# A change to a kernel

A Trainium2 kernel in raw Bass for eight cores. Each change is traced through the code before it is run; then its result is given, and at the end why.

## The inputs

From the reference program:

~~~python
kernel_name = 'mk_recurrent_d1_jaxref_2048_bf96e6'
def setup_inputs(seed: int = 0):
    np.random.seed(seed)
    _w = jnp.asarray
    def _L0_attn_setup():
        import jax, jax.numpy as jnp
        import numpy as np
        NUM_HEADS = 16
        ROPE_BASE = 10000.0
        def build_rope_cache(seq_len, n_elem):
            theta = 1.0 / ROPE_BASE ** (jnp.arange(0, n_elem, 2, dtype=jnp.float32) / n_elem)
            idx_theta = jnp.outer(jnp.arange(seq_len, dtype=jnp.float32), theta)
            return jnp.stack([jnp.cos(idx_theta), jnp.sin(idx_theta)], axis=-1)
        def apply_rope(x, rope):
            B, H, T, D = x.shape
            xt = x.transpose(0, 2, 1, 3)
            xs = xt.reshape(B, T, H, D // 2, 2)
            rc = rope[:T].reshape(1, T, 1, D // 2, 2)
            cos, sin = (rc[..., 0], rc[..., 1])
            x0, x1 = (xs[..., 0], xs[..., 1])
            out = jnp.stack([x0 * cos - x1 * sin, x1 * cos + x0 * sin], axis=-1)
            return out.reshape(B, T, H, D).transpose(0, 2, 1, 3)
        key = jax.random.key(seed)
        k1, k2, k3 = jax.random.split(key, 3)
        B, T, C = (2, 2048, 2048)
        x = jax.random.normal(k1, (B, T, C), dtype=jnp.float32)
        w_atten = jax.random.normal(k2, (3 * C, C), dtype=jnp.float32) * (1.0 / np.sqrt(C))
        w_proj = jax.random.normal(k3, (C, C), dtype=jnp.float32) * (1.0 / np.sqrt(C))
        return {'x': x, 'w_atten': w_atten, 'w_proj': w_proj}
    _L0_attn_in = _L0_attn_setup()
    def _L0_ffn_setup():
        import jax, jax.numpy as jnp
        import numpy as np
        def _sparsify_2to4(h):
            B, S, I = h.shape
            g = h.reshape(B, S, I // 4, 4)
            a = jnp.abs(g)
            _, idx = jax.lax.top_k(a, 2)
            pos = jnp.arange(4)
            mask = (pos == idx[..., 0:1]) | (pos == idx[..., 1:2])
            return (g * mask.astype(g.dtype)).reshape(B, S, I)
        key = jax.random.key(seed)
        k1, k2, k3, k4 = jax.random.split(key, 4)
        B, S, H, I = (4, 2048, 2048, 8192)
        x = jax.random.normal(k1, (B, S, H), dtype=jnp.float32)
        w_gate = jax.random.normal(k2, (H, I), dtype=jnp.float32) / np.sqrt(H)
        w_up = jax.random.normal(k3, (H, I), dtype=jnp.float32) / np.sqrt(H)
        w_down = jax.random.normal(k4, (I, H), dtype=jnp.float32) / np.sqrt(I)
        return {'x': x, 'w_gate': w_gate, 'w_up': w_up, 'w_down': w_down}
    _L0_ffn_in = _L0_ffn_setup()
    _d = {
        "L0_attn_x": _L0_attn_in["x"],
        "L0_attn_w_atten": _L0_attn_in["w_atten"],
        "L0_attn_w_proj": _L0_attn_in["w_proj"],
        "L0_ffn_w_gate": _L0_ffn_in["w_gate"],
        "L0_ffn_w_up": _L0_ffn_in["w_up"],
        "L0_ffn_w_down": _L0_ffn_in["w_down"],
    }
    _x0 = _d["L0_attn_x"]
    _d["L0_attn_x"] = jax.random.normal(jax.random.fold_in(jax.random.key(seed), 1), (4, 2048, 2048), dtype=_x0.dtype)
    del _x0
    return _d
~~~

## The kernel

This version passes the check below. Parts that the changes do not touch are left out, as marked.

~~~python
import numpy as np
import ml_dtypes
from contextlib import ExitStack
import concourse.bass as bass
import concourse.mybir as mybir
from concourse.bass_utils import run_bass_kernel_spmd
F32 = mybir.dt.float32
BF16 = mybir.dt.bfloat16
ALU = mybir.AluOpType
AF = mybir.ActivationFunctionType
B, T, C, H, D, I = 4, 2048, 2048, 16, 128, 8192
NF = C // 128
NG = H // 2
NGB = I // 512
NGU = 8 * NGB
NA = 6 * NG
NFP = 4
NPIECE = NA + 16 + NGU + 64
WIDE = 1152
EARLY = 128 + 8 * WIDE
SCALE = float(1.0 / np.sqrt(128.0))
LN_EPS = 1e-5
class Arena:
    def __init__(self, ap, cols):
        self.ap = ap
        self.cols = cols
        self.ptr = 0
        self.marks = []
    def alloc(self, f32cols, dtype=F32):
        f32cols = int(f32cols)
        a = self.ptr
        assert a + f32cols <= self.cols, f"arena overflow {a}+{f32cols}>{self.cols}"
        self.ptr = a + f32cols
        v = self.ap[:, a:a + f32cols]
        if dtype == BF16:
            v = v.bitcast(BF16)
        return v
    def mark(self):
        self.marks.append(self.ptr)
    def release(self):
        self.ptr = self.marks.pop()
SEMS = [
    "dFL", "dID", "dMK", "dRC", "dRS", "v_const",
    "dX0", "dX1", "dX2", "dX3", "v_bs", "v_ba", "a_ln", "a_rs", "v_mn", "a_bn", "v_nx", "a_nx", "p_xt", "a_xe",
    *[f"dA{i}" for i in range(7)], *[f"dB{i}" for i in range(8)],
    "p_u", "a_u", "dSW0", "dSW1", "a_sw", "dT0", "dT1", "dT2", "v_t1", "v_t2", "v_ro",
    "p_s", "v_mx", "v_nm", "a_ex", "v_rc", "v_nr", "p_pv", "a_y",
    "dYS", "dYL0", "dYL1", "p_pj", "dXI0", "dXI1", "dXI2", "dXI3", "v_c1", "v_c2",
    "p_gt", "p_up", "a_si", "v_h", "a_hb",
    "v_T", "v_gs", "p_w", "a_s1", "a_m5g", "a_s2", "a_g1", "a_g2", "v_c22", "v_c12", "v_h0", "v_h1",
    "v_sp", "v_fs", "dHB", "dHF", *[f"dF{i}" for i in range(12)],
    "v_ws", "p_m", "a_m5", "v_e", "v_y", "v_ue", "v_uc", "v_vy", "v_v12", "v_v21", "v_vd", "v_12", "v_21",
    "a_g", "dOUT",
]
NROUND = 32
ND = 3
LAST = 63
WS0 = 4 * (LAST + 1 - ND)
SETS = [(0, 1, 2, 6), (3, 4, 5, 7)]
BANK_OF = {1: 0, 2: 0, 6: 1, 3: 1, 7: 2, 4: 2, 5: 3}
SUM_OF = {5: 0, 6: 1, 7: 2, 3: 3}
PRODUCT_OF_GSUM = [5, 6, 7, 3]
NWS = 6
PRODUCTS = [("s", 0, 0, True), ("r", 1, 1, True), ("s", 1, 2, True), ("r", 0, 0, False),
            ("s", 2, 1, False), ("s", 3, 2, False), ("s", 4, 3, True)]
PRODUCT_OF_SUM = [0, 2, 4, 5, 6]
SUMS = [((0, 0), (0, 1), ALU.add), ((0, 0), (1, 1), ALU.add), ((1, 0), (1, 1), ALU.add),
        ((0, 1), (1, 1), ALU.subtract), ((1, 0), (0, 0), ALU.subtract)]
FORM_SUMS = [((1, 0), (0, 0), ALU.subtract), ((0, 0), (1, 1), ALU.add), ((0, 1), (1, 1), ALU.subtract),
             ((1, 0), (1, 1), ALU.add), ((0, 0), (0, 1), ALU.add)]
FORM_AT = [5, 0, 1, 2, 6, 3, 4]
PIECE_OF = {("k", 0): 0, ("q", 0): 1, ("k", 1): 4, ("q", 1): 5}
class Plan:
    def __init__(self, p):
# ... lines 75 to 77 left out
        self.nb = self.own // 128
        self.nw = H * self.nb
        self.nln = 16 if p else 9
        self.keys = 128 * self.nln
        self.nt = 2 if p else 3
        self.tw = self.own // self.nt
        self.qt = [(i * self.tw, self.tw) for i in range(self.nt)]
        self.kt = [(i * 384, 384) for i in range(3)] + ([(1152, 448), (1600, 448)] if p else [])
        self.vt = [list(range(2 * i, min(2 * i + 2, self.nln))) for i in range((self.nln + 1) // 2)]
        self.ahead = p == 0
        self.npe = 2 if self.ahead else 1
        self.npb = 3
        self.npt = 5 if self.ahead else 3
        self.pvlag = 4 if self.ahead else 3
        self.npv = 2
        self.order = [0, 1, 2, 4, 5, 6, 7, 3, 8] if self.ahead else list(range(self.nb))
        self.banks = [[0, 2, 0, 3, 2, 0, 2, 0, 0], [3, 0, 2, 0, 0, 2, 0, 2, 1]] if self.ahead else [[0] * self.nb] * 2
        self.lag = 2 if self.ahead else 1
        self.nraw = self.lag + 1
        self.nfill = 2 * self.nt
        self.nra = 6 if p else 7
        self.nrb = 8 if p else 6
        self.npair = ND * self.nt
        self.th = self.own // 2
        self.nh = 1 if p else 2
        self.sw = self.th // self.nh
# ... lines 104 to 152 left out
        self.rope_no = {u: r for r, u in enumerate(self.ropes)}
        self.last_unit = [max(u for u, un in enumerate(self.units[:self.nqkv]) if un[0] == n // 6 and
                              (n % 6 in (2, 3) if un[1] == "v" else PIECE_OF[un[1], un[2]] == n % 6))
                          for n in range(NA)]
# ... lines 157 to 161 left out
    def products(self):
        self.stream = []
        for R in range(ND, LAST + 1):
            if self.nh == 2:
                self.stream += [(R, k, j) for k in (1, 5, 6, 2, 7, 3, 4) for j in range(2)]
            else:
                self.stream += [(R, 1, 0)] if R == ND else []
                self.stream += [(R, k, 0) for k in (5, 6, 2, 7, 3)]
                self.stream += [(R + 1, 1, 0)] if R < LAST else []
                self.stream += [(R, 4, 0)]
        self.count = {x: n + 1 for n, x in enumerate(self.stream)}
    def sub(self, R, j):
        return (R - ND) * self.nh + j
    def spans(self, t):
        out, at = [], t * self.tw
        while at < (t + 1) * self.tw:
            end = min((t + 1) * self.tw, (at // self.th + 1) * self.th)
            out.append((at // self.th, at % self.th, (end - 1) % self.th + 1, at - t * self.tw))
            at = end
        return out
    def rows_done(self, gb):
        return self.npair + self.sub(4 * gb + 3, self.nh - 1) + 1
    def bank(self, r, slot):
        return 2 * slot + (r % 2 if self.nh == 1 else 0)
    def matmuls(self, u):
        g, kind, h2, t = self.units[u]
        if kind == "v":
            return 16 * len(self.vt[t]), 256
        if kind in ("gate", "up"):
            return 16, self.tw
        return 16, (self.kt if kind == "k" else self.qt)[t][1]
    def block(self, w):
        return self.order[w % self.nb]
    def blocks(self, w):
        return self.nln - self.nb + self.block(w) + 1
    def scores_at(self, w):
        return 512 * self.banks[w // self.nb % 2][self.block(w)]
    def windows(self):
        stream = [(u, mi, self.matmuls(u)[1]) for u in range(self.nstart, len(self.units))
                  for mi in range(self.matmuls(u)[0])]
        total = sum(s[2] for s in stream)
        want = [60 + self.blocks(w) if self.ahead else 27 + self.blocks(w) for w in range(self.nw)]
        if self.p:
            want = [x if w < self.nb * (H - 1) else 0.65 * x for w, x in enumerate(want)]
# ... lines 206 to 209 left out
        for w in range(self.nw + 1):
            two = []
            for share in ((0.5, 0.5) if self.ahead else (0.3, 0.7)):
                if w < self.nw:
                    due += share * want[w] / sum(want) * total
                part = []
                while pos < len(stream) and spent + stream[pos][2] / 2 <= due + 0.001:
                    u, mi, cols = stream[pos]
                    if part and part[-1][0] == u:
                        part[-1] = (u, part[-1][1], mi + 1)
                    else:
# ... lines 221 to 228 left out
            for u in ended[0] + ended[1]:
                slot_of[u] = w
        assert pos == len(stream)
        for w in range(self.nw):
            for u in self.needed(w):
                assert slot_of[u] <= w - 1 - self.lag, (self.p, w, u, slot_of[u])
            assert slot_of[self.value_unit(w)] <= w + self.pvlag - 1, (self.p, w)
    def needed(self, w):
        h, j = w // self.nb, self.block(w)
        end = 128 * self.blocks(w)
        out = [self.no[h // 2, "k", h % 2, t] for t, (c0, _) in enumerate(self.kt) if c0 < end]
        return out + [self.no[h // 2, "q", h % 2, t] for t, (c0, _) in enumerate(self.qt) if c0 < 128 * (j + 1)]
    def value_unit(self, w):
        return self.no[w // self.nb // 2, "v", 0, (self.blocks(w) - 1) // 2]
PLANS = [Plan(0), Plan(1)]
class Buffers:
    def __init__(self, A, P):
        KB = 256
        own, tw, th, w = P.own, P.tw, P.th, P.sw
        A.ptr = KB // 2
        XN = A.ptr
        self.xn_own = A.alloc(8 * own, BF16).rearrange("p (c x) -> p c x", x=own)
        YALL = A.ptr
        self.yav = A.alloc(8 * own, BF16).rearrange("p (c x) -> p c x", x=own)
        A.ptr = YALL
        x_at = [EARLY, EARLY + 8 * KB, EARLY + 16 * KB, YALL if P.p else EARLY + 24 * KB]
        self.x_nat = [A.ap[:, a:a + 8 * KB] for a in x_at]
        A.ptr = max(x_at) + 8 * KB
        RING = max(A.ptr, YALL + 8 * own)
        assert P.p == 0 or YALL + 8 * own + 2 * w <= RING
        A.ptr = RING
        self.ringA = [A.alloc(4 * KB, BF16) for _ in range(P.nra)]
        half, kw = P.keys // 2, max(x for _, x in P.kt)
        def three(n, cols):
            return [A.alloc(cols, BF16) for _ in range(n)]
        def values_of(cols):
            return A.alloc(cols, BF16).rearrange("p (j d) -> p j d", d=256)
        if P.p:
            self.rcos, self.rsin = three(2, half)
            self.kh, self.qh = three(3, half), three(3, own // 2)
            self.vg = [values_of(128 * P.nln) for _ in range(2)]
        else:
            self.kh, self.raw = three(3, half), three(P.nraw, kw // 2)
            self.mk, self.id = three(2, 64)
            vg1 = values_of(128 * P.nln)
            self.qh = three(3, own // 2)
            self.rcos, = three(1, half)
        PEXP = A.ptr
        self.pexp = [A.alloc(P.keys) for _ in range(P.npe)]
        self.pbf = three(P.npb, half)
        PT = A.ptr
        self.pT = [v.rearrange("p (k x) -> p k x", x=128) for v in three(P.npt, half)]
        if P.p:
            self.mk, self.id = three(2, 64)
            self.raw = three(P.nraw, kw // 2)
        else:
            self.vg = [values_of(128 * P.nln), vg1]
            self.rsin, = three(1, half)
        self.xsw = three(P.nraw, kw // 2)
        self.t1 = A.alloc(kw)
        self.t2 = A.alloc(kw)
        if P.p:
            self.xn_other = A.alloc(36 * KB, BF16).rearrange("p (c x) -> p c x", x=WIDE)
        ATT_END = A.ptr
        A.ptr = PEXP if P.p else PT
        self.xb = [A.alloc(4 * KB, BF16) for _ in range(2)]
        def by_half(v, rows):
            return [v[:, i * rows * th:(i + 1) * rows * th].rearrange("p (r x) -> p r x", x=th) for i in range(2)]
        A.ptr = YALL
        odd_q, odd_h = by_half(A.alloc(4 * own), 4), by_half(A.alloc(2 * own, BF16), 4)
        self.hs = by_half(A.alloc(2 * own, BF16), 4)
        A.ptr = RING
        self.ringB = [A.alloc(4 * KB, BF16) for _ in range(P.nrb)]
        HILO = A.ptr
# ... lines 303 to 306 left out
        QE = A.ptr
# ... lines 308 to 310 left out
        HBE = A.ptr
# ... lines 312 to 314 left out
        SG = A.ptr
# ... lines 316 to 320 left out
        H = A.ptr
# ... lines 322 to 326 left out
        FS = A.ptr
# ... lines 328 to 330 left out
        keep = [A.ap[:, FS + i * tw:FS + (i + 1) * tw] for i in range(2 * P.nfill)]
        assert FS + 2 * P.nfill * tw <= A.ptr and (P.p or ATT_END <= FS)
        self.graw = keep[0::2]
        self.uraw = keep[1::2]
        T1, T2, QE1 = T0 + 4 * th, T0 + 8 * th, QE + 4 * th
        if P.p:
            E = A.ptr
# ... lines 338 to 342 left out
        A.ptr = QE
        self.y_back = A.alloc(8 * own, BF16).rearrange("p (c x) -> p c x", x=own)
        A.ptr = T0 + 8 * th
        self.x_in = [A.alloc(own) for _ in range(4)]
        A.ptr = XN
        self.acc = [A.alloc(own) for _ in range(NF)]
        assert A.ptr <= RING
        self.e = A.ap[:, SG:SG + th]
        self.y = A.ap[:, SG + th:SG + 2 * th]
        self.m5 = m5[:, 0:th]
def build_nc():
    nc = bass.Bass("TRN2", target_bir_lowering=False)
    which = nc.dram_tensor("which", [1, 1], mybir.dt.int32, kind="ExternalInput").ap()
    xN = nc.dram_tensor("xN", [T, C], F32, kind="ExternalInput").ap()
    xT = nc.dram_tensor("xT", [C, WIDE], F32, kind="ExternalInput").ap()
    wqkv = nc.dram_tensor("wqkv", [NA, 128, 2048], F32, kind="ExternalInput").ap()
    wp = nc.dram_tensor("wp", [16, 128, 2048], F32, kind="ExternalInput").ap()
    wgu = nc.dram_tensor("wgu", [NGU, 128, 2048], F32, kind="ExternalInput").ap()
    wd = nc.dram_tensor("wd", [64, 128, 2048], F32, kind="ExternalInput").ap()
    ropeC = nc.dram_tensor("ropeC", [128, T], BF16, kind="ExternalInput").ap()
    ropeS = nc.dram_tensor("ropeS", [128, T], BF16, kind="ExternalInput").ap()
    ident = nc.dram_tensor("ident", [128, 128], BF16, kind="ExternalInput").ap()
    mask = nc.dram_tensor("mask", [128, 128], BF16, kind="ExternalInput").ap()
    out = nc.dram_tensor("out", [C, WIDE], F32, kind="ExternalOutput").ap()
    d_y = nc.dram_tensor("d_y", [128, 16 * WIDE], BF16).ap()
    d_F = nc.dram_tensor("d_F", [28 * 128, 4 * WIDE], BF16).ap()
    d_Fv = d_F.rearrange("(g f p) x -> p g f x", f=7, p=128)
    st = ExitStack()
    ARENA_COLS = 53120
    arena_t = st.enter_context(nc.sbuf_tensor("arena", [128, ARENA_COLS], F32))
    A = Arena(arena_t.ap(), ARENA_COLS)
# ... lines 374 to 382 left out
    rc = [A.alloc(1) for _ in range(2)]
    flag = A.alloc(1).bitcast(mybir.dt.int32)
    assert A.ptr <= 128
    BUFFERS = [Buffers(A, P) for P in PLANS]
    nc.const_aps.register(F32, LN_EPS, eps_c[:, 0:1])
    psum = st.enter_context(nc.psum_tensor("ps", [128, 8 * 512], F32)).ap()
    ps = [psum[:, i * 512:(i + 1) * 512] for i in range(8)]
    psX = [v[:].bitcast(BF16).rearrange("p (c x) -> p c x", x=128) for v in ps]
    psB = psum.rearrange("p (b x) -> p b x", x=512)
    S = {name: st.enter_context(nc.semaphore(name)) for name in SEMS}
    def wait_piece(e, P, n):
        if n < NA:
            e.wait_ge(S[f"dA{n % P.nra}"], 32 * (n // P.nra + 1))
        else:
            e.wait_ge(S[f"dB{(n - NA) % P.nrb}"], 16 * ((n - NA) // P.nrb + 1))
    def wait_bank(e, P, bank):
        if bank < 6:
            m = max(x for x in range(P.npair) if x % 3 == bank // 2) if P.p == 0 or bank >= 2 else -1
            if m >= P.nfill:
                e.wait_ge(S["v_h" if bank % 2 else "a_si"], m + 1)
            else:
                e.wait_ge(S["a_ex"], P.nw)
        else:
            e.wait_ge(S["a_y"], P.nw)
    def wait_piece_free(e, P, n):
        b = n - NA
        if b < 0:
            e.wait_ge(S["p_u"], P.last_unit[n] + 1)
        elif b < NFP:
            e.wait_ge(S["p_u"], P.nqkv + 2 * (P.nt * (b // 2) + P.nt - 1) + b % 2 + 1)
        elif b < 2 * ND:
            e.wait_ge(S["p_up" if b % 2 else "p_gt"], P.nt * (b // 2 + 1) - P.nfill)
        elif b < NGU:
            e.wait_ge(S["v_gs"], 4 * (b // 2 - ND) + (3 if b % 2 else 4))
            e.wait_ge(S["p_w"], P.count[b // 2, 4 if b % 2 else 2, P.nh - 1])
        elif b < NGU + 64:
            r = (b - NGU) // 2
            e.wait_ge(S["v_ws"], 5 * r + 5)
            e.wait_ge(S["p_m"], 7 * r + 4)
        else:
            e.wait_ge(S["p_pj"], P.nt * (b - NGU - 63))
    def prog_sync(e, P, M):
        def swap(r):
            u = P.ropes[r]
            cols = P.matmuls(u)[1]
            e.wait_ge(S["a_u"], u + 1)
            if r >= P.nraw:
                e.wait_ge(S["v_t2"], r - P.nraw + 1)
            b = r % P.nraw
            e.dma_start(out=M.xsw[b][0:64, 0:cols], in_=M.raw[b][64:128, 0:cols]).then_inc(S[f"dSW{b}"], 16)
            e.dma_start(out=M.xsw[b][64:128, 0:cols], in_=M.raw[b][0:64, 0:cols]).then_inc(S[f"dSW{b}"], 16)
# ... lines 434 to 443 left out
        def turn(w):
            n = P.blocks(w)
            e.wait_ge(S["v_nr"], w + 1)
            if w >= P.npt:
                e.wait_ge(S["p_pv"], w - P.npt + 1)
            e.dma_start_transpose(out=M.pT[w % P.npt][:, 0:n, :],
                                  in_=M.pbf[w % 3][:, 0:128 * n]).then_inc(S[f"dT{w % 3}"], 16)
        for w in range(P.nw):
            if not P.ahead:
                for u in P.early[w] + P.late[w]:
                    if u in P.rope_no:
# ... lines 455 to 458 left out
        def load_form(n):
            g, k, b = n // 7, n % 7, P.form_slot[n]
            before = P.form_before[n]
            if before is not None:
                e.wait_ge(S["p_m"], 7 * (8 * (before // 7) + 7) + before % 7 + 1)
            e.dma_start(out=M.form[b].rearrange("p c x -> p (c x)"),
                        in_=d_Fv[:, g, FORM_AT[k], 0:8 * P.th]).then_inc(S[f"dF{b}"], 16)
        def store_plain(gb):
            g, c0, c1 = gb // 4, gb % 4 * 2 * P.th, (gb % 4 + 1) * 2 * P.th
            e.wait_ge(S["v_sp"], 16 * (gb + 1))
            e.dma_start(out=d_Fv[:, g, 5, c0:c1].rearrange("p (c x) -> p c x", x=P.th),
                        in_=M.hs[1][:, 2:4, :]).then_inc(S["dHB"], 16)
            e.dma_start(out=d_Fv[:, g, 6, c0:c1].rearrange("p (c x) -> p c x", x=P.th),
                        in_=M.hs[0][:, 0:2, :]).then_inc(S["dHB"], 16)
        def store_sums(gb):
            g, c0, c1 = gb // 4, gb % 4 * 2 * P.th, (gb % 4 + 1) * 2 * P.th
            e.wait_ge(S["v_fs"], 5 * (gb + 1))
            e.dma_start(out=d_Fv[:, g, 0:5, c0:c1],
                        in_=M.fs.rearrange("p f c x -> p f (c x)")).then_inc(S["dHF"], 16)
# ... lines 478 to 513 left out
        def load_x(f):
            e.dma_start(out=M.x_in[f % 4][:], in_=xT[f * 128:(f + 1) * 128, 0:P.own]).then_inc(S[f"dXI{f % 4}"], 16)
        for half in range(2):
            e.wait_ge(S["p_m"], P.y_after[half])
            e.dma_start(out=M.y_back[:, 8 * half:8 * half + 8, :].rearrange("p c x -> p (c x)"),
                        in_=d_y[:, 8 * half * P.own:8 * (half + 1) * P.own]).then_inc(S[f"dYL{half}"], 16)
        for f in range(4):
            e.wait_ge(S["p_m"], P.x_after[f])
# ... lines 522 to 529 left out
    def prog_tensor(e, P, M):
        def xn(tok, cols, f):
            if tok >= P.tok0:
                return M.xn_own[:, f, tok - P.tok0:tok - P.tok0 + cols]
            return M.xn_other[:, f, tok:tok + cols]
        def steps(part):
            for u, m0, m1 in part:
# ... lines 537 to 549 left out
                elif kind == "v":
                    if m0 == 0:
                        wait_piece(e, P, 6 * g + 2)
                        wait_piece(e, P, 6 * g + 3)
                    wv = [M.ringA[(6 * g + 2 + i) % P.nra][:].rearrange("p (c d) -> p c d", d=256) for i in range(2)]
                    for mi in range(m0, m1):
                        tc, f = P.vt[t][mi // NF], mi % NF
                        if g == 0 and f == 0:
                            e.wait_ge(S["a_xe"], 2 * (tc + 1))
                        mm = e.matmul(bank[:, (mi // NF) * 256:(mi // NF + 1) * 256], xn(tc * 128, 128, f),
                                      wv[f // 8][:, f % 8, :], start=(f == 0), stop=(f == NF - 1))
                else:
# ... lines 562 to 564 left out
                    if m0 == 0:
                        wait_piece(e, P, n)
                        if g == 0:
                            e.wait_ge(S["a_xe"], 2 * ((tok + cols + 127) // 128))
                    w = M.ringA[n % P.nra][:].rearrange("p (c d) -> p c d", d=128)
                    for f in range(m0, m1):
                        mm = e.matmul(bank[:, 0:cols], w[:, f, :], xn(tok, cols, f),
# ... lines 572 to 574 left out
        def turn_x(i):
            e.wait_ge(S["a_nx" if i % 2 else "v_nx"], i // 2 + 1)
            for b in range(2):
                if i >= 2:
                    e.wait_ge(S["a_xe"], 2 * (i - 2) + b + 1)
                for c in range(8):
                    mm = e.transpose(psX[2 * (i % 2) + b][:, c, :],
                                     M.xb[i % 2][:, (8 * b + c) * 128:(8 * b + c + 1) * 128], M.id[:])
                mm.then_inc(S["p_xt"])
        def scores(w):
# ... lines 585 to 589 left out
            if w == 0:
                e.wait_ge(S["a_xe"], 2 * P.nln)
            elif not P.ahead:
                e.wait_ge(S["a_ex"], w)
            elif w >= 2:
# ... lines 595 to 600 left out
            mm.then_inc(S["p_s"])
        def values(w):
            h, n = w // P.nb, P.blocks(w)
            e.wait_ge(S[f"dT{w % 3}"], 16 * (w // 3 + 1))
            if w >= P.npv:
                e.wait_ge(S["a_y"], w - P.npv + 1)
            e.wait_ge(S["a_u"], P.value_unit(w) + 1)
            v = M.vg[(h // 2) % 2]
            for k in range(n):
                mm = e.matmul(ps[7 - w % P.npv][:, 0:128], v[:, k, (h % 2) * 128:(h % 2 + 1) * 128], M.pT[w % P.npt][:, k, :],
                              start=(k == 0), stop=(k == n - 1))
            mm.then_inc(S["p_pv"])
# ... lines 613 to 621 left out
        for w in range(P.nw):
            scores(w)
            if P.ahead:
                steps(P.parts[w][0])
                if w >= P.pvlag:
                    values(w - P.pvlag)
            else:
                if w >= P.pvlag:
                    values(w - P.pvlag)
                steps(P.parts[w][0])
            steps(P.parts[w][1])
        def gate_up(m, up):
            b = 2 * (m % 3) + up
            n = NA + 2 * (m // P.nt) + up
            wait_piece(e, P, n)
            if b < 4:
                e.wait_ge(S["a_ex"], P.nw)
            else:
                e.wait_ge(S["a_u"], len(P.units))
            w = M.ringB[(n - NA) % P.nrb][:].rearrange("p (c d) -> p c d", d=128)
            for f in range(NF):
                mm = e.matmul(ps[b][:, 0:P.tw], w[:, f, :], M.xn_own[:, f, m % P.nt * P.tw:(m % P.nt + 1) * P.tw],
                              start=(f == 0), stop=(f == NF - 1))
            mm.then_inc(S["p_up" if up else "p_gt"])
        m = P.nfill
        if P.ahead:
            values(P.nw - 4)
            values(P.nw - 3)
            gate_up(m, 0)
            values(P.nw - 2)
            gate_up(m, 1)
            gate_up(m + 1, 0)
            values(P.nw - 1)
            gate_up(m + 1, 1)
        else:
            values(P.nw - 3)
            gate_up(m, 0)
            values(P.nw - 2)
            gate_up(m, 1)
            gate_up(m + 1, 0)
            values(P.nw - 1)
            gate_up(m + 1, 1)
        for m in range(P.nfill + 2, P.npair):
            gate_up(m, 0)
            gate_up(m, 1)
        def gate_up_product(R, k, j):
            i = P.sub(R, j)
# ... lines 669 to 716 left out
            for c in range(8):
                mm = e.matmul(ps[bank][:, 0:P.sw], w[:, c, :], x[:, c, :],
                              start=(k in (1, 5) and c == 0), stop=(c == 7), skip_group_check=k not in (1, 5))
            mm.then_inc(S["p_w"])
        for R, k, j in P.stream:
            gate_up_product(R, k, j)
        def product(r, k):
# ... lines 724 to 734 left out
            w = w.rearrange("p (c d) -> p c d", d=128)
            before = r - (1 if P.nh == 2 else 2)
            if not first:
                e.wait_ge(S[("a_m5", "v_e", "v_y")[slot]], r + 1)
            elif before >= 0:
                e.wait_ge(S[("v_12", "v_21", "v_uc", "v_vd")[slot]], before + 1)
            elif k == 0:
                e.wait_ge(S["a_g1"], P.nsub)
# ... lines 743 to 747 left out
            for j in range(P.nh):
                for c in range(8):
                    mm = e.matmul(psB[:, b + j, 0:P.sw], w[:, c, :],
                                  M.form[P.form_slot[n]][:, c, j * P.sw:(j + 1) * P.sw],
                                  start=(first and c == 0), stop=(c == 7), skip_group_check=not first)
            mm.then_inc(S["p_m"])
        for r in range(NROUND):
# ... lines 755 to 771 left out
    def prog_scalar(e, P, M):
        def leave(u):
# ... lines 774 to 785 left out
            else:
# ... lines 787 to 794 left out
                e.copy(M.raw[b][:, 0:cols], bank[:, 0:cols]).then_inc(S["a_u"])
                if P.ahead:
                    e.wait_ge(S["a_u"], u + 1)
                    if r >= P.nraw:
# ... lines 799 to 801 left out
                elif u < P.nstart:
# ... lines 803 to 806 left out
                    e.dma_start(out=M.xsw[b][64:128, 0:cols], in_=M.raw[b][0:64, 0:cols]).then_inc(S[f"dSW{b}"], 16)
        def leave_y(w):
            h, j = w // P.nb, P.block(w)
            e.wait_ge(S["p_pv"], w + 1)
            e.copy(M.yav[:, h, j * 128:(j + 1) * 128], ps[7 - w % P.npv][:, 0:128]).then_inc(S["a_y"])
# ... lines 812 to 826 left out
        for i in range(P.nln):
            e.wait_ge(S["v_ba"], i + 1)
            if i >= 2 and i % 2 == 0:
                e.wait_ge(S["v_nx"], i // 2)
            elif i >= 2:
# ... lines 832 to 851 left out
        for w in range(P.nw):
# ... lines 853 to 860 left out
            e.activation(M.pexp[w % P.npe][:, 0:n], psum[:, P.scores_at(w):P.scores_at(w) + n], AF.Exp,
                         bias=nm[w % 2][:], scale=SCALE, accum_out=den[w % 2][:]).then_inc(S["a_ex"])
            if w >= P.pvlag:
                leave_y(w - P.pvlag)
            for u in P.late[w]:
                leave(u)
        def activate(m):
            if m < P.nfill:
                e.wait_ge(S["a_u"], P.nqkv + 2 * m + 1)
                src = M.graw[m]
            else:
                e.wait_ge(S["p_gt"], m + 1 - P.nfill)
                src = ps[2 * (m % 3)][:, 0:P.tw]
            if m >= 2:
                e.wait_ge(S["v_h"], m - 1)
            e.activation(M.sgd[m % 2][:], src, AF.Silu).then_inc(S["a_si"])
        def square_pair(m):
            r, t = m // P.nt, m % P.nt
            e.wait_ge(S["v_h"], m + 1)
            spans = P.spans(t)
            for half, x0, x1, at in spans:
                e.activation(M.q[0][half][:, r, x0:x1], M.hd[m % 2][:, at:at + x1 - x0], AF.Square)
            for half, x0, x1, at in spans[:-1]:
                e.copy(M.hbf[0][half][:, r, x0:x1], M.hd[m % 2][:, at:at + x1 - x0])
            half, x0, x1, at = spans[-1]
            e.copy(M.hbf[0][half][:, r, x0:x1], M.hd[m % 2][:, at:at + x1 - x0]).then_inc(S["a_hb"])
        if P.ahead:
            leave_y(P.nw - 4)
            leave_y(P.nw - 3)
            activate(0)
            activate(1)
            square_pair(0)
            leave_y(P.nw - 2)
            activate(2)
            square_pair(1)
            activate(3)
            square_pair(2)
            leave_y(P.nw - 1)
        else:
            for w in range(P.nw - P.pvlag, P.nw - 1):
                leave_y(w)
            activate(0)
            activate(1)
            leave_y(P.nw - 1)
            square_pair(0)
        m = 4 if P.ahead else 2
        square_pair(m - 1)
        for m in range(m, P.npair):
            activate(m)
            if m > (4 if P.ahead else 2):
                square_pair(m - 1)
        square_pair(P.npair - 1)
        def seed_b(R, j):
            i = P.sub(R, j)
            a, b, _, _ = SETS[i % 2]
            e.wait_ge(S["p_w"], P.count[R, 1, j])
            if i >= 2:
                e.wait_ge(S["v_c12"], i - 1)
            else:
                wait_bank(e, P, b)
            e.copy(ps[b][:, 0:P.sw], ps[a][:, 0:P.sw]).then_inc(S["a_s1"])
        def keep_m5(R, j):
            i = P.sub(R, j)
            e.wait_ge(S["p_w"], P.count[R, 5, j])
            if i >= 2:
                e.wait_ge(S["v_c12"], i - 1)
            else:
                e.wait_ge(S["v_h"], P.npair)
            e.copy(M.m5g[i % 2], ps[SETS[i % 2][3]][:, 0:P.sw]).then_inc(S["a_m5g"])
        def seed_c(R, j):
            i = P.sub(R, j)
            _, b, c, _ = SETS[i % 2]
            e.wait_ge(S["p_w"], P.count[R, 6, j])
            if i >= 2:
                e.wait_ge(S["v_h0"], i - 1)
            else:
                wait_bank(e, P, c)
            e.copy(ps[c][:, 0:P.sw], ps[b][:, 0:P.sw]).then_inc(S["a_s2"])
        def silu_near(R, j):
            i = P.sub(R, j)
            e.wait_ge(S["p_w"], P.count[R, 2, j])
            if i >= 2:
                e.wait_ge(S["v_h0"], i - 1)
            e.activation(M.sg[i % 2][0], ps[SETS[i % 2][0]][:, 0:P.sw], AF.Silu).then_inc(S["a_g1"])
        def silu_far(R, j):
            i = P.sub(R, j)
            e.wait_ge(S["v_c12"], i + 1)
            if i >= 2:
                e.wait_ge(S["v_h1"], i - 1)
            e.activation(M.sg[i % 2][1], M.c12[i % 2], AF.Silu).then_inc(S["a_g2"])
        def square(R, j):
            i, gb = P.sub(R, j), R // 4
            own = slice(j * P.sw, (j + 1) * P.sw)
            e.wait_ge(S["v_h1"], i + 1)
            if gb == 1:
                e.wait_ge(S["dYS"], 16)
            if gb >= 2:
                e.wait_ge(S["v_sp"], 16 * (gb - 1))
            for half in range(2):
                e.activation(M.q[gb % 2][half][:, R % 4, own], M.h[i % 2][:, half, :], AF.Square)
            e.copy(M.hbf[gb % 2][0][:, R % 4, own], M.h[i % 2][:, 0, :])
            e.copy(M.hbf[gb % 2][1][:, R % 4, own], M.h[i % 2][:, 1, :]).then_inc(S["a_hb"])
# ... lines 963 to 988 left out
        def silu_rows(r):
            k = 2 * (r - 24)
            e.wait_ge(S["v_uc"], r + 1)
            e.wait_ge(S["v_v12"], r - 23)
            e.activation(M.acc[k][:], M.acc[k][:], AF.Silu).then_inc(S["a_g"])
            e.wait_ge(S["v_v21"], r - 23)
            e.wait_ge(S["v_vd"], r + 1)
            e.activation(M.acc[k + 1][:], M.acc[k + 1][:], AF.Silu).then_inc(S["a_g"])
# ... lines 997 to 1007 left out
    def prog_vector(e, P, M):
# ... lines 1009 to 1032 left out
        def normalise(i):
            e.wait_ge(S["v_ba"], i + 1)
            e.wait_ge(S["a_rs"], i + 1)
            if i >= 2:
                e.wait_ge(S["p_xt"], 2 * (i - 2) + 2)
            e.tensor_scalar(M.xb[i % 2][:], M.x_nat[i % 4][:], bmv[i % 2][:, 0:1], rs[i % 2][:, 0:1],
                            ALU.subtract, ALU.mult).then_inc(S["v_nx"])
# ... lines 1040 to 1070 left out
        def largest(w):
            b = w % 2
            e.wait_ge(S["p_s"], w + 1)
            if w >= 2:
                e.wait_ge(S["v_nm"], w - 1)
            e.tensor_reduce(mx[b][:], psum[:, P.scores_at(w):P.scores_at(w) + 128 * P.blocks(w)],
                            mybir.AxisListType.X, ALU.max).then_inc(S["v_mx"])
            e.wait_ge(S["v_mx"], w + 1)
            if w >= 2:
                e.wait_ge(S["a_ex"], w - 1)
            e.tensor_scalar_mul(nm[b][:], mx[b][:], -SCALE).then_inc(S["v_nm"])
        def divide(w):
            b, n = w % 2, 128 * P.blocks(w)
            e.wait_ge(S["a_ex"], w + 1)
            if w >= 2:
                e.wait_ge(S["v_nr"], w - 1)
            e.reciprocal(rc[b][:], den[b][:]).then_inc(S["v_rc"])
            e.wait_ge(S["v_rc"], w + 1)
            if w >= 3:
                e.wait_ge(S[f"dT{w % 3}"], 16 * (w // 3))
            e.tensor_scalar_mul(M.pbf[w % P.npb][:, 0:n], M.pexp[w % P.npe][:, 0:n],
                                rc[b][:, 0:1]).then_inc(S["v_nr"])
        for w in range(P.nw + 1):
# ... lines 1094 to 1103 left out
            if w >= P.lag:
                for u in P.early[w - P.lag] + P.late[w - P.lag]:
                    if u in P.rope_no:
                        rope(P.rope_no[u])
        def thin(gb, half, step):
            c = 16 * gb + 8 * half
            q, hi, lo = M.q[gb % 2][half], M.hi, M.lo
# ... lines 1111 to 1131 left out
            else:
# ... lines 1133 to 1136 left out
                else:
                    e.wait_ge(S["dYS"], 16)
                e.tensor_tensor(M.hs[half], M.hbf[gb % 2][half], M.mkv, ALU.mult).then_inc(S["v_sp"])
        def form_sums(gb, which=range(5)):
            quarter = [[M.hs[t][:, 2 * i:2 * i + 2, :] for t in range(2)] for i in range(2)]
            e.wait_ge(S["v_sp"], 16 * (gb + 1))
            if gb:
                e.wait_ge(S["dHF"], 16 * gb)
            for f in which:
                (i0, t0), (i1, t1), op = FORM_SUMS[f]
                e.tensor_tensor(M.fs[:, f], quarter[i0][t0], quarter[i1][t1], op).then_inc(S["v_fs"])
# ... lines 1148 to 1163 left out
        def thin_then(gb, r):
            if r == 0:
                thin(gb, 0, 1)
            elif r == 1:
                thin(gb, 0, 5)
                thin(gb, 0, 6)
            elif r == 2:
                thin(gb, 1, 1)
                thin(gb, 1, 2)
            else:
                thin(gb, 1, 7)
                thin(gb, 1, 8)
        def x_form(i):
            near0, far0 = M.xn_own[:, 0:8, 0:P.th], M.xn_own[:, 0:8, P.th:2 * P.th]
            near1, far1 = M.xn_own[:, 8:16, 0:P.th], M.xn_own[:, 8:16, P.th:2 * P.th]
            if i:
                e.wait_ge(S["v_T"], i)
            if i == 0 and P.ahead:
                for k in range(3):
                    e.wait_ge(S[f"dT{k}"], 16 * (P.nw // 3))
            elif i == 1 and P.ahead:
                e.wait_ge(S["p_pv"], P.nw - 3)
            elif i < 3:
                e.wait_ge(S["p_pv"], P.nw)
            if i == 0:
                e.tensor_tensor(M.tf[0], far0, near0, ALU.subtract).then_inc(S["v_T"])
            elif i == 1:
                e.tensor_tensor(M.tf[1], far1, M.tf[0], ALU.subtract).then_inc(S["v_T"])
            elif i == 2:
                e.tensor_tensor(M.tf[2], near1, M.tf[1], ALU.subtract).then_inc(S["v_T"])
            else:
                e.wait_ge(S["p_up"], P.npair - P.nfill)
                e.tensor_tensor(far0, far1, far0, ALU.subtract).then_inc(S["v_T"])
        def gate_sum(R, i):
            s = 4 * (R - ND) + i
            if i == 0:
                wait_piece(e, P, NA + 2 * R)
                wait_piece(e, P, NA + 2 * R + 1)
            if s >= NWS:
                R0, i0 = ND + (s - NWS) // 4, (s - NWS) % 4
                e.wait_ge(S["p_w"], P.count[R0, PRODUCT_OF_GSUM[i0], P.nh - 1])
            gate, up = M.ringB[2 * R % P.nrb], M.ringB[(2 * R + 1) % P.nrb]
            a11, a12 = gate[:, 0:1024], gate[:, 1024:2048]
            a21, a22 = up[:, 0:1024], up[:, 1024:2048]
            to = M.ws[s % NWS][:]
            if i == 0:
                e.tensor_tensor(to, a21, a22, ALU.add).then_inc(S["v_gs"])
            elif i == 1:
                e.wait_ge(S["v_gs"], s)
                e.tensor_tensor(to, M.ws[(s - 1) % NWS][:], a11, ALU.subtract).then_inc(S["v_gs"])
            elif i == 2:
                e.tensor_tensor(to, a11, a21, ALU.subtract).then_inc(S["v_gs"])
            else:
                e.wait_ge(S["v_gs"], s - 1)
                e.tensor_tensor(to, a12, M.ws[(s - 2) % NWS][:], ALU.subtract).then_inc(S["v_gs"])
        def up_far(R, j):
            i = P.sub(R, j)
            e.wait_ge(S["p_w"], P.count[R, 7, j])
            e.wait_ge(S["a_m5g"], i + 1)
            if i >= 2:
                e.wait_ge(S["v_h1"], i - 1)
            e.tensor_tensor(M.c22[i % 2], ps[SETS[i % 2][2]][:, 0:P.sw], M.m5g[i % 2], ALU.add).then_inc(S["v_c22"])
        def gate_far(R, j):
            i = P.sub(R, j)
            e.wait_ge(S["p_w"], P.count[R, 3, j])
            if i >= 2:
                e.wait_ge(S["a_g2"], i - 1)
            e.tensor_tensor(M.c12[i % 2], ps[SETS[i % 2][1]][:, 0:P.sw], M.m5g[i % 2], ALU.add).then_inc(S["v_c12"])
        def multiply(R, j):
            i = P.sub(R, j)
            e.wait_ge(S["p_w"], P.count[R, 4, j])
            e.wait_ge(S["a_g1"], i + 1)
            e.wait_ge(S["a_hb"], P.npair + i - 1)
            e.tensor_tensor(M.h[i % 2][:, 0, :], M.sg[i % 2][0], ps[SETS[i % 2][2]][:, 0:P.sw],
                            ALU.mult).then_inc(S["v_h0"])
            e.wait_ge(S["a_g2"], i + 1)
            e.wait_ge(S["v_c22"], i + 1)
            e.tensor_tensor(M.h[i % 2][:, 1, :], M.sg[i % 2][1], M.c22[i % 2], ALU.mult).then_inc(S["v_h1"])
        def weight_sum(r, i):
# ... lines 1243 to 1252 left out
            else:
                before = WS0 + s - NWS
                e.wait_ge(S["p_w"], P.count[ND + before // 4, PRODUCT_OF_GSUM[before % 4], P.nh - 1])
            w = [M.ringB[(pc[j] - NA) % P.nrb][:, 1024 * h:1024 * h + 1024] for j, h in enumerate((i0, i1))]
            e.tensor_tensor(M.ws[(WS0 + s) % NWS][:], w[0], w[1], op).then_inc(S["v_ws"])
        def halves(v):
            return v.rearrange("p (j x) -> p j x", x=P.sw)
# ... lines 1260 to 1325 left out
                e.tensor_tensor(o22, bd, y_, ALU.add).then_inc(S["v_vd"])
        for m in range(P.npair):
            e.wait_ge(S["a_si"], m + 1)
            if m < P.nfill:
                e.wait_ge(S["a_u"], P.nqkv + 2 * m + 2)
                up = M.uraw[m]
            else:
                e.wait_ge(S["p_up"], m + 1 - P.nfill)
                up = ps[2 * (m % 3) + 1][:, 0:P.tw]
            if m >= 2:
                e.wait_ge(S["a_hb"], m - 1)
            e.tensor_tensor(M.hd[m % 2][:], M.sgd[m % 2][:], up, ALU.mult).then_inc(S["v_h"])
            if m == (1 if P.ahead else 0):
                x_form(0)
            elif m == (3 if P.ahead else 1):
                gate_sum(ND, 0)
                gate_sum(ND, 1)
            elif m == 2:
                x_form(1)
            elif m == (4 if P.ahead else 3):
                gate_sum(ND, 2)
                gate_sum(ND, 3)
            elif m == (5 if P.ahead else 4):
                x_form(2)
        x_form(3)
        for R in range(ND, LAST + 1):
            if R > ND:
                for j in range(P.nh):
                    multiply(R - 1, j)
            if R < LAST:
                gate_sum(R + 1, 0)
                gate_sum(R + 1, 1)
# ... lines 1358 to 1396 left out
            e.wait_ge(S[f"dXI{f % 4}"], 16 * (f // 4 + 1))
            e.tensor_tensor(tile, tile, M.x_in[f % 4][:, t * P.tw:(t + 1) * P.tw], ALU.add).then_inc(S["v_c2"])
        e.wait_ge(S["dOUT"], 16 * NF * P.nt)
    def prog_gpsimd(e, P, M):
        for n in range(NPIECE):
            if n in P.behind:
                e.wait_ge(S[f"dX{P.behind[n] % 4}"], 16 * (P.behind[n] // 4 + 1))
            if n < NA:
                if n >= P.nra:
                    wait_piece_free(e, P, n - P.nra)
                p = P.first[n] if n < 6 else n
                b = p % P.nra
                if n >= P.nra:
                    wait_piece(e, P, n - 1)
                e.dma_start(out=M.ringA[b][:, 0:1024], in_=wqkv[p][:, 0:1024]).then_inc(S[f"dA{b}"], 16)
                if n >= P.nra:
                    e.wait_ge(S[f"dA{b}"], 32 * (n // P.nra) + 16)
                e.dma_start(out=M.ringA[b][:, 1024:2048], in_=wqkv[p][:, 1024:2048]).then_inc(S[f"dA{b}"], 16)
            else:
                b = n - NA
                if b >= P.nrb:
                    wait_piece_free(e, P, n - P.nrb)
                elif b >= P.nra:
                    e.wait_ge(S["v_ro"], len(P.ropes))
                else:
                    wait_piece_free(e, P, max(x for x in range(NA) if x % P.nra == b))
                if b < NGU:
                    src = wgu[b]
                elif b < NGU + 64:
                    src = wd[b - NGU]
                else:
                    src = wp[b - NGU - 64]
                e.dma_start(out=M.ringB[b % P.nrb][:], in_=src).then_inc(S[f"dB{b % P.nrb}"], 16)
    def by_core(e, prog):
        e.wait_ge(S["dFL"], 16)
        f = e.alloc_register("which_" + prog.__name__)
        e.reg_load(f, flag[0:1, 0:1])
        with e.If_eq(f, 0):
            prog(e, PLANS[0], BUFFERS[0])
        with e.Else():
            prog(e, PLANS[1], BUFFERS[1])
    def run_sync(e):
        e.dma_start(out=flag[0:1, 0:1], in_=which[:]).then_inc(S["dFL"], 16)
        for i in range(3):
            e.dma_start(out=BUFFERS[0].x_nat[i][:], in_=xN[i * 128:(i + 1) * 128, :]).then_inc(S[f"dX{i}"], 16)
        by_core(e, prog_sync)
    def run_tensor(e):
        by_core(e, prog_tensor)
    def run_scalar(e):
        by_core(e, prog_scalar)
    def run_vector(e):
        by_core(e, prog_vector)
    def run_gpsimd(e):
        by_core(e, prog_gpsimd)
# ... lines 1451 to 1458 left out
def _host_stage(x_full, w_atten, w_proj, w_gate, w_up, w_down):
# ... lines 1460 to 1462 left out
    wv = w_atten[2 * C:3 * C].reshape(NG, 256, 2, 8, 128).transpose(0, 2, 4, 3, 1).reshape(NG, 2, 128, 2048)
    wqkv = np.ascontiguousarray(np.stack(
        [wk[0::2], wq[0::2], wv[:, 0], wv[:, 1], wk[1::2], wq[1::2]], axis=1)).reshape(NA, 128, 2048)
    wpp = np.ascontiguousarray(w_proj.reshape(16, 128, NF, 128).transpose(0, 3, 2, 1)).reshape(16, 128, 2048)
# ... lines 1467 to 1478 left out
    for core in range(8):
# ... lines 1480 to 1483 left out
        in_maps.append({
            "which": np.full((1, 1), p, dtype=np.int32),
            "xN": np.ascontiguousarray(x_full[b]), "xT": xTc,
            "wqkv": wqkv, "wp": wpp,
            "wgu": wgu, "wd": wdp,
            "ropeC": rope_c, "ropeS": rope_s,
# ... lines 1490 to 1511 left out
~~~

## The check

Each version is built for the chip and then run in the instruction-level simulator with its race detector on. The run must end, and the outputs must be finite and agree with the reference within bounds. A version can fail by a data race, a semaphore race, a deadlock, NaN or inf, wrong values, a read of memory that it has not written, or a refusal by the build. The simulator fills memory that was never written with NaN and refuses most reads of bytes that still belong to an earlier tile.

## Change 1, to the kernel above

~~~diff
--- before.py
+++ after.py
@@ -87,8 +87,8 @@
         self.ahead = p == 0
         self.npe = 2 if self.ahead else 1
         self.npb = 3
-        self.npt = 5 if self.ahead else 3
-        self.pvlag = 4 if self.ahead else 3
+        self.npt = 6 if self.ahead else 3
+        self.pvlag = 5 if self.ahead else 3
         self.npv = 2
         self.order = [0, 1, 2, 4, 5, 6, 7, 3, 8] if self.ahead else list(range(self.nb))
         self.banks = [[0, 2, 0, 3, 2, 0, 2, 0, 0], [3, 0, 2, 0, 0, 2, 0, 2, 1]] if self.ahead else [[0] * self.nb] * 2
@@ -277,7 +277,7 @@
         self.pexp = [A.alloc(P.keys) for _ in range(P.npe)]
         self.pbf = three(P.npb, half)
         PT = A.ptr
-        self.pT = [v.rearrange("p (k x) -> p k x", x=128) for v in three(P.npt, half)]
+        turned = three(P.npt if P.p else 5, half)
         if P.p:
             self.mk, self.id = three(2, 64)
             self.raw = three(P.nraw, kw // 2)
@@ -287,6 +287,12 @@
         self.xsw = three(P.nraw, kw // 2)
         self.t1 = A.alloc(kw)
         self.t2 = A.alloc(kw)
+        if P.p == 0:
+            TAIL = A.ptr
+            A.ptr = 44672
+            assert TAIL <= A.ptr
+            turned += three(1, half)
+        self.pT = [v.rearrange("p (k x) -> p k x", x=128) for v in turned]
         if P.p:
             self.xn_other = A.alloc(36 * KB, BF16).rearrange("p (c x) -> p c x", x=WIDE)
         ATT_END = A.ptr
@@ -645,14 +651,14 @@
             mm.then_inc(S["p_up" if up else "p_gt"])
         m = P.nfill
         if P.ahead:
-            values(P.nw - 4)
-            values(P.nw - 3)
+            for w in range(P.nw - P.pvlag, P.nw - 2):
+                values(w)
             gate_up(m, 0)
+            gate_up(m, 1)
             values(P.nw - 2)
-            gate_up(m, 1)
             gate_up(m + 1, 0)
+            gate_up(m + 1, 1)
             values(P.nw - 1)
-            gate_up(m + 1, 1)
         else:
             values(P.nw - 3)
             gate_up(m, 0)
@@ -885,16 +891,18 @@
             half, x0, x1, at = spans[-1]
             e.copy(M.hbf[0][half][:, r, x0:x1], M.hd[m % 2][:, at:at + x1 - x0]).then_inc(S["a_hb"])
         if P.ahead:
-            leave_y(P.nw - 4)
-            leave_y(P.nw - 3)
+            for w in range(P.nw - P.pvlag, P.nw - 2):
+                leave_y(w)
             activate(0)
             activate(1)
             square_pair(0)
-            leave_y(P.nw - 2)
             activate(2)
             square_pair(1)
+            leave_y(P.nw - 2)
             activate(3)
             square_pair(2)
+            activate(4)
+            square_pair(3)
             leave_y(P.nw - 1)
         else:
             for w in range(P.nw - P.pvlag, P.nw - 1):
@@ -903,11 +911,11 @@
             activate(1)
             leave_y(P.nw - 1)
             square_pair(0)
-        m = 4 if P.ahead else 2
+        m = 5 if P.ahead else 2
         square_pair(m - 1)
         for m in range(m, P.npair):
             activate(m)
-            if m > (4 if P.ahead else 2):
+            if m > (5 if P.ahead else 2):
                 square_pair(m - 1)
         square_pair(P.npair - 1)
         def seed_b(R, j):
@@ -1335,14 +1343,14 @@
             if m >= 2:
                 e.wait_ge(S["a_hb"], m - 1)
             e.tensor_tensor(M.hd[m % 2][:], M.sgd[m % 2][:], up, ALU.mult).then_inc(S["v_h"])
-            if m == (1 if P.ahead else 0):
+            if m == (2 if P.ahead else 0):
                 x_form(0)
-            elif m == (3 if P.ahead else 1):
+            elif m == (4 if P.ahead else 1):
                 gate_sum(ND, 0)
                 gate_sum(ND, 1)
-            elif m == 2:
+            elif m == (3 if P.ahead else 2):
                 x_form(1)
-            elif m == (4 if P.ahead else 3):
+            elif m == (6 if P.ahead else 3):
                 gate_sum(ND, 2)
                 gate_sum(ND, 3)
             elif m == (5 if P.ahead else 4):
@@ -1406,11 +1414,15 @@
                     wait_piece_free(e, P, n - P.nra)
                 p = P.first[n] if n < 6 else n
                 b = p % P.nra
-                if n >= P.nra:
+                if n >= P.nra and P.p:
                     wait_piece(e, P, n - 1)
+                elif n >= P.nra:
+                    e.wait_ge(S[f"dA{(n - 1) % P.nra}"], 32 * ((n - 1) // P.nra) + 16)
                 e.dma_start(out=M.ringA[b][:, 0:1024], in_=wqkv[p][:, 0:1024]).then_inc(S[f"dA{b}"], 16)
-                if n >= P.nra:
+                if n >= P.nra and P.p:
                     e.wait_ge(S[f"dA{b}"], 32 * (n // P.nra) + 16)
+                elif n >= P.nra:
+                    wait_piece(e, P, n - 1)
                 e.dma_start(out=M.ringA[b][:, 1024:2048], in_=wqkv[p][:, 1024:2048]).then_inc(S[f"dA{b}"], 16)
             else:
                 b = n - NA
~~~

### Trace

1. The hunks, in order.
 - Plan, core kind 0 only (`ahead`): `npt` 5→6, `pvlag` 4→5. This touches the `pT` slots, the lag of `values` and `leave_y`, and the assert on `value_unit`.
 - Buffers: the first five `pT` tiles stay in place and a sixth is put at column 44672.
 - Tensor tail: `values` and `gate_up` reordered; banks 0 to 3, 6 and 7.
 - Scalar tail: `leave_y`, `activate` and `square_pair` reordered; the loop starts at 5.
 - Vector: `x_form` and `gate_sum` moved to later values of `m`.
 - GpSimd: for kind 0 the waits around the two halves of each `wqkv` piece change; semaphores `dA0` to `dA6`.

2. Slots of `pT`. Kind 0 has `nb` 9 and `nw` 144. `turn(w)` waits `p_pv >= w - npt + 1`, so turn(6) waits for 1, which values(0) gives; turn(143) waits for 138, which covers window 137, the last user of slot 143 % 6 = 5. Reader and writer both index `w % P.npt`. The slot rotation is sound.

3. Do `dT` waits still name one transpose each? `divide(w)` waits `dT{w%3} >= 16*(w//3)` before it writes `pbf[w % P.npb]`, and `turn(w)` waits for `v_nr`. So turn(w) is issued only after turn(w-3) has landed. values(140) waits dT2 >= 16*47, and no later transpose on dT2 can supply part of that. This closes.

4. Steady state, trip w = 70. Tensor does scores(70), part 0, values(65). values(65) waits `a_y >= 64`, given by leave_y(63), which scalar issues in its trip 68. leave_y(65) follows exp(70) and waits `p_pv >= 66`. No cycle appears among these printed waits. The bodies of `scores`, `leave` and `windows` are partly left out, so the bank waits and the spread of units are not judged. The printed assert `slot_of[self.value_unit(w)] <= w + self.pvlag - 1` gets looser by one trip.

5. Space. Kind 0 has half = 576 and own = 1152. RING is 18560; `ringA` ends at 25728, `qh` at 31040, `rcos` at 31616, `pexp` at 33920, `pbf` at 35648, five `pT` tiles at 38528, and `t2` at 41600. Thus TAIL = 41600 <= 44672 holds, and the sixth tile is 44672 to 45248. `ATT_END` becomes 45248 and must be <= FS. The lines that set FS are left out, so the assert cannot be formed. The arena of 53120 columns is not exceeded by the tile.

6. Tail, tensor against scalar. Tensor: values(139, 140, 141), gate_up(6,0), gate_up(6,1), values(142), gate_up(7,0), gate_up(7,1), values(143). Scalar: leave_y(139, 140, 141), activate 0 and 1, square 0, activate 2, square 1, leave_y(142), activate 3, square 2, activate 4, square 3, leave_y(143). values(142) needs a_y 141, from leave_y(140); values(143) needs a_y 142, from leave_y(141). gate_up(6) uses banks 0 and 1, gate_up(7) banks 2 and 3, and both wait a_ex 144; values use 6 and 7. Could activate(4) hang? It waits v_h 3, that is, vector m = 2, which needs a_si 3 and a_hb 1; both are earlier on scalar. square_pair(3) waits v_h 4, so vector m = 3 needs a_hb 2, from square 1. The x_form(0) between them waits dT at 16*48, which needs turn(143), and that needs `p_pv >= 138`. No deadlock.

7. Scalar counts. m becomes 5: square_pair(4) first, then activate(5) without a square, then activate(6) and square_pair(5), ending with square_pair(8). Each pair is squared once, in order.

8. Vector tail. x_form(0) at m = 2 follows a_si 3, so p_pv is at least 142; windows 142 and 143 then live in slots 4 and 5. x_form(1) at m = 3 follows activate(3), so p_pv >= 143. gate_sum(ND,0) at m = 4 also precedes leave_y(143). Do `tf` or `ws` meet slot 4 (37952 to 38528) or slot 5? Their addresses are in left-out lines, so this stays undecided. x_form(2) waits for p_pv 144 itself. gate_sum(ND,2) at m = 6 precedes the later gate sums in program order, so `v_gs` keeps its sequence.

9. GpSimd, kind 0, nra = 7. For n < 7 both halves of each piece go out with no wait between them, each adding 16 to the same `dA{b}`. Trip n = 7: `wait_ge(S[f"dA{(n - 1) % P.nra}"], 32 * ((n - 1) // P.nra) + 16)` is dA6 >= 16. Both halves of piece 6 are already in flight on dA6. Which increment meets 16? Either half may, or a mixture, for instance 8 from each. The Trainium skill's DMA page says that two DMAs in flight sharing one semaphore can fill each other's count, since each engine posts its own +1.

10. Does a later order close that? Trip n = 8 waits dA{0} >= 32*1+16 = 48. Piece 7's first half was issued after dA6 >= 16; then `wait_piece(e, P, n - 1)` waited dA6 >= 32, about piece 6; then piece 7's second half was issued. The old line between the halves, `e.wait_ge(S[f"dA{b}"], 32 * (n // P.nra) + 16)`, is now under `and P.p`. So for kind 0 nothing makes the first half of piece 7 land before its second half starts, and 48 can be met by either. Middle trip n = 24 (dA2 >= 112) and the last n = 47 (dA4 >= 208) have the same form. Both halves come from one queue, but the skill's DMA page says that a queue does not order completions, so the queue does not close it.

11. Is data harmed? The first half of piece n goes to `ringA[n % 7]`, freed by `wait_piece_free` on p_u, and readers wait for the full 32 multiples in `wait_piece`. The ambiguous wait only throttles, so no wrong value follows. Yet it is still a wait that different increments can meet, which the check names as a failure in itself. In kind 1 the old waits remain: the count 32k+16 is awaited before the second half is issued, so only the first half can give it.

12. Weighing. The partial-count wait on `dA` arises on the first ring reuse, n = 7, early in the run, and at every later piece through 47. The possible overlaps in step 8 and the FS assert in step 5 rest on hidden addresses. The forecast is a semaphore race on `dA6`, or on the next `dA` wait.

Verdict before the run: it fails with a semaphore race (chance of passing: 12 in 100).

### Result

The version failed with a semaphore race.

~~~text
SemaphoreRace: Pool (I-55653) waits for semaphore $126 dA6 >= 16, which can be met by Pool (I-55650) (incremented it to 16) and also by Pool (I-55651) (incremented it to 32): on hardware the wait may pass after either.
~~~

## Trying a fix

Steps 9 and 10 found it: dA6 >= 16 at n = 7 is open to both halves of piece 6, I-55650 and I-55651. With both halves in flight, only full counts are unambiguous for kind 0; dropping the partial wait also mends n = 8 to 47.

~~~diff
--- before.py
+++ after.py
@@ -1417,6 +1417,4 @@
                 if n >= P.nra and P.p:
                     wait_piece(e, P, n - 1)
-                elif n >= P.nra:
-                    e.wait_ge(S[f"dA{(n - 1) % P.nra}"], 32 * ((n - 1) // P.nra) + 16)
                 e.dma_start(out=M.ringA[b][:, 0:1024], in_=wqkv[p][:, 0:1024]).then_inc(S[f"dA{b}"], 16)
                 if n >= P.nra and P.p:
~~~

Kind 0 now waits only for full multiples of 32 on dA, between the halves of the next piece. The slot stays guarded by p_u, and increments seven pieces later follow both the Pool wait and the readers' waits. Up to three halves may be in flight instead of two; the first seven pieces already allow more. The main risk is a hidden overlap of the sixth pT tile or the reordered tail with left-out addresses. Chance of passing: 80 in 100.

The patched version passed the check.

The pass confirms that full counts on `dA` close the race; the patched version was not run on a chip. The patch cures it, giving up the pacing of piece n's first half by piece n - 1, so three halves may fly. The forecast's "follow both the Pool wait and the readers' waits" is false for pieces 0 to 5: Pool's first such wait, at n = 7, names piece 6, so p_u, after the readers' waits, orders their successors.

## Why change 1 failed

The rule, from the message and the Trainium skill's DMA page: a count that takes some but not all of the increments of two DMAs in flight on one semaphore has no single maker. Earlier, a half count was awaited only on slot reuse, before the second half was issued. On a chip the wait may pass early, but it only paces Pool's issue; readers wait for multiples of 32, after both halves. No printed line shows harm (not run).

The trace in hindsight. Steps 9 and 10 decided it. The counts in step 10 hold on recount: trip 24 waits for piece 23, 23 // 7 = 3, so 32*3+16 = 112 on dA2, and n = 47 gives piece 46, dA4, 32*6+16 = 208. One phrase in step 8 is too strong: `gate_sum(ND, 0)` "also precedes leave_y(143)". The printed waits order the two neither way, so it only may run first. Steps 5 and 8 rested on left-out addresses; the patched version keeps the sixth `pT` tile and the tail order unchanged and passes, so those doubts close in the simulator. Step 4 left the bank waits open, and that pass closes them likewise.

To carry over. When two DMAs that share a semaphore can be in flight together, check every wait on a count below their joint total, above all one that a change adds: it needs a single possible maker. Otherwise wait for the full total, issue the second DMA only after the wait for the first, or give each DMA a semaphore of its own.
